# Prologue reordered so the first batch's token mixing precedes the qkv and projection weight transposes, with score tiles and token products interleaved differently in the batch loop

A Trainium2 kernel in raw Bass, reviewed for correctness before it was run.

## The reference

~~~python
import numpy as np
import jax
import jax.numpy as jnp
def _softmax(x, axis=-1):
    return jax.nn.softmax(x, axis=axis)
def _gelu(x):
    return jax.nn.gelu(x, approximate=True)
def _silu(x):
    return jax.nn.silu(x)
def _sigmoid(x):
    return jax.nn.sigmoid(x)
def _layernorm(x, axis=-1, eps=1e-05):
    m = jnp.mean(x, axis=axis, keepdims=True)
    v = jnp.var(x, axis=axis, keepdims=True)
    return (x - m) / jnp.sqrt(v + eps)
def _scatter_add(tgt, idx, src, axis=0):
    return tgt.at[idx].add(src)
def _segment_sum(src, seg, n):
    return jax.ops.segment_sum(src, seg, n)
kernel_name = 'mk_vit_tower_d1_tok_img1024_r4_d5178e'
def setup_inputs(seed: int=0):
    np.random.seed(seed)
    _w = jnp.asarray
    def _rec_inputs():
        import jax
        import jax.numpy as jnp
        _rk = jax.random.key(seed)
        x = -0.000125008 + 0.999885 * jax.random.normal(jax.random.fold_in(_rk, 1), (4, 512, 256, 4), jnp.float32)
        return x
    x = _rec_inputs()
    def _L0_tok_setup():
        import jax, jax.numpy as jnp
        import numpy as np
        key = jax.random.key(seed)
        k1, k2, k3 = jax.random.split(key, 3)
        B, H, I, O, Dp1 = (4, 512, 256, 256, 4)
        x = jax.random.normal(k1, (B, H, I, Dp1), dtype=jnp.float32)
        weight = 0.1 * jax.random.normal(k2, (O, Dp1), dtype=jnp.float32)
        weighted_sum = 0.1 * jax.random.normal(k3, (O, I), dtype=jnp.float32)
        return {'x': x, 'weight': weight, 'weighted_sum': weighted_sum}
    _L0_tok_all = _L0_tok_setup()
    _L0_tok_in = {k: v for k, v in _L0_tok_all.items() if k in ('weight', 'weighted_sum')}
    del _L0_tok_all
    def _L0_attn_setup():
        import jax, jax.numpy as jnp
        import numpy as np
        DIM = 256
        HEADS = 16
        HEAD_DIM = DIM // HEADS
        K = 13
        NS = K // 2
        SCALE = HEAD_DIM ** (-0.5)
        key = jax.random.key(seed)
        ks = jax.random.split(key, 5)
        B, L = (2, 1024)
        x = jax.random.normal(ks[0], (B, L, DIM), jnp.float32)
        qkv_w = jax.random.normal(ks[1], (3 * DIM, DIM), jnp.float32) * 0.02
        qkv_b = jnp.zeros((3 * DIM,), jnp.float32)
        rpb = jax.random.normal(ks[2], (HEADS, 2 * K - 1), jnp.float32) * 0.02
        proj_w = jax.random.normal(ks[3], (DIM, DIM), jnp.float32) * 0.02
        proj_b = jnp.zeros((DIM,), jnp.float32)
        return dict(x=x, qkv_w=qkv_w, qkv_b=qkv_b, rpb=rpb, proj_w=proj_w, proj_b=proj_b)
    _L0_attn_all = _L0_attn_setup()
    _L0_attn_in = {k: v for k, v in _L0_attn_all.items() if k in ('qkv_w', 'qkv_b', 'rpb', 'proj_w', 'proj_b')}
    del _L0_attn_all
    def _L0_ffn_setup():
        import jax, jax.numpy as jnp
        import numpy as np
        DM = 256
        NEXPERTS = 32
        EXPERTSETS = 4
        EXPERTSIZE = 32
        BATCH, SEQ = (4, 512)
        key = jax.random.key(seed)
        k0, k1, k2, k3 = jax.random.split(key, 4)
        scale = 0.02
        x = jax.random.normal(k0, (BATCH, SEQ, DM), jnp.float32)
        controller = jax.random.normal(k1, (DM, NEXPERTS, EXPERTSETS), jnp.float32) * scale
        f1 = jax.random.normal(k2, (DM, NEXPERTS, EXPERTSETS, EXPERTSIZE), jnp.float32) * scale
        bias = jnp.zeros((NEXPERTS, EXPERTSETS, EXPERTSIZE), jnp.float32)
        f2 = jax.random.normal(k3, (NEXPERTS, EXPERTSETS, EXPERTSIZE, DM), jnp.float32) * scale
        return {'x': x, 'controller': controller, 'f1': f1, 'bias': bias, 'f2': f2}
    _L0_ffn_all = _L0_ffn_setup()
    _L0_ffn_in = {k: v for k, v in _L0_ffn_all.items() if k in ('controller', 'f1', 'bias', 'f2')}
    del _L0_ffn_all
    return {'x': x, 'L0_tok_weight': _L0_tok_in['weight'], 'L0_tok_weighted_sum': _L0_tok_in['weighted_sum'], 'L0_attn_qkv_w': _L0_attn_in['qkv_w'], 'L0_attn_qkv_b': _L0_attn_in['qkv_b'], 'L0_attn_rpb': _L0_attn_in['rpb'], 'L0_attn_proj_w': _L0_attn_in['proj_w'], 'L0_attn_proj_b': _L0_attn_in['proj_b'], 'L0_ffn_controller': _L0_ffn_in['controller'], 'L0_ffn_f1': _L0_ffn_in['f1'], 'L0_ffn_bias': _L0_ffn_in['bias'], 'L0_ffn_f2': _L0_ffn_in['f2']}
def reference(x, L0_tok_weight, L0_tok_weighted_sum, L0_attn_qkv_w, L0_attn_qkv_b, L0_attn_rpb, L0_attn_proj_w, L0_attn_proj_b, L0_ffn_controller, L0_ffn_f1, L0_ffn_bias, L0_ffn_f2):
    import jax
    import jax.numpy as jnp
    def _L0_tok_ref(x, weight, weighted_sum):
        import jax, jax.numpy as jnp
        import numpy as np
        return jnp.einsum('bhid,oi,od->bho', x, weighted_sum, weight)
    def _L0_attn_ref(x, qkv_w, qkv_b, rpb, proj_w, proj_b):
        import jax, jax.numpy as jnp
        import numpy as np
        DIM = 256
        HEADS = 16
        HEAD_DIM = DIM // HEADS
        K = 13
        NS = K // 2
        SCALE = HEAD_DIM ** (-0.5)
        B, L, C = x.shape
        qkv = (x @ qkv_w.T + qkv_b).reshape(B, L, 3, HEADS, HEAD_DIM).transpose(2, 0, 3, 1, 4)
        q, k, v = (qkv[0] * SCALE, qkv[1], qkv[2])
        i = jnp.arange(L)
        ni = jnp.clip(i - NS, 0, L - K)
        pi = NS + jnp.where(i < NS, NS - i, 0) + jnp.where(i + NS >= L, L - i - 1 - NS, 0)
        j = jnp.arange(K)
        nbr = ni[:, None] + j[None, :]
        bidx = pi[:, None] + j[None, :]
        kg = k[:, :, nbr, :]
        vg = v[:, :, nbr, :]
        attn = jnp.einsum('bhld,bhlkd->bhlk', q, kg) + rpb[:, bidx][None]
        attn = jax.nn.softmax(attn, axis=-1)
        out = jnp.einsum('bhlk,bhlkd->bhld', attn, vg)
        out = out.transpose(0, 2, 1, 3).reshape(B, L, C)
        return out @ proj_w.T + proj_b
    def _L0_ffn_ref(x, controller, f1, bias, f2):
        import jax, jax.numpy as jnp
        import numpy as np
        DM = 256
        NEXPERTS = 32
        EXPERTSETS = 4
        EXPERTSIZE = 32
        BATCH, SEQ = (4, 512)
        B, L, d = x.shape
        t = controller.shape[1]
        g = L // t
        grouped = x.reshape(B, g, t, d)
        logits = jnp.einsum('bgtd,des->bgtes', grouped, controller)
        tie = jnp.linspace(0.0, 1e-06, t, dtype=logits.dtype).reshape(t, 1, 1)
        logits = logits + tie
        perm = (logits == jnp.max(logits, axis=-3, keepdims=True)).astype(x.dtype)
        perm = jax.lax.stop_gradient(perm)
        dispatched = jnp.einsum('bgtd,bgtes->bgesd', grouped, perm)
        inner = jax.nn.relu(jnp.einsum('bgesd,desf->bgesf', dispatched, f1) + bias)
        intermediate = jnp.einsum('bgesf,esfd->bgesd', inner, f2)
        out = jnp.einsum('bgesd,bgtes->bgtd', intermediate, perm)
        return out.reshape(B, L, d)
    h = _L0_tok_ref(x, L0_tok_weight, L0_tok_weighted_sum)
    h = h + _L0_attn_ref(_layernorm(h, axis=-1), L0_attn_qkv_w, L0_attn_qkv_b, L0_attn_rpb, L0_attn_proj_w, L0_attn_proj_b)
    h = h + _L0_ffn_ref(_layernorm(h, axis=-1), L0_ffn_controller, L0_ffn_f1, L0_ffn_bias, L0_ffn_f2)
    return h
_drawn_inputs = setup_inputs
def setup_inputs(seed=0):
    import zlib
    import numpy as np
    out = dict(_drawn_inputs(seed))
    spreads = {'L0_attn_qkv_b': (0.0, 0.1), 'L0_attn_proj_b': (0.0, 0.1), 'L0_ffn_bias': (0.0, 0.1)}
    factors = {'L0_attn_rpb': 7.167}
    for name, (base, spread) in spreads.items():
        noise = np.random.default_rng([zlib.crc32(name.encode()), seed]).standard_normal(out[name].shape)
        drawn = base * np.exp(spread * noise) if base else spread * noise
        out[name] = jnp.asarray(drawn.astype(out[name].dtype))
    for name, factor in factors.items():
        out[name] = (out[name] * factor).astype(out[name].dtype)
    return out
~~~

## The kernel before

This version passed the check below.

Parts that the change does not touch are left out, as marked.

~~~python
from contextlib import ExitStack
import numpy as np
import concourse.bass as bass
from concourse import mybir
F32 = mybir.dt.float32
F32R = mybir.dt.float32r
ALU = mybir.AluOpType
ACT = mybir.ActivationFunctionType
AX = mybir.AxisListType
P = 128
BATCH, SEQ, C, TAPS = 4, 512, 256, 4
TILES = SEQ // P
NT = BATCH * TILES
KIN = C * TAPS
HEADS, HD, WIN = 16, 16, 13
RPB = 2 * WIN - 1
BLK = 16
KEYS = 32
NBLK = SEQ // BLK
MASKED = -1.0e38
EPS = 1e-5
GROUP = 32
NG = BATCH * SEQ // GROUP
EXPERTS, FF = 128, 32
ROUND = 8
PREP = (5, 4)
HIGH0 = (4, 3)
SBUF_FROM, SBUF_TO = 2 * 1024, 229344
def key_base(blk):
    return min(max(BLK * blk - 8, 0), SEQ - KEYS)
def neighbourhood(blk, q):
    query = BLK * blk + q
    first = min(max(query - WIN // 2, 0), SEQ - WIN)
    return first - key_base(blk), first - query + WIN - 1
def build(nc, x, w_taps, w_sum, qkv_w, qkv_b, rpb, proj_w, proj_b, controller, f1, f_bias, f2, ties, out):
    x_d = x.rearrange("b (t p) i d -> (b t) p (i d)", p=P)
# ... lines 37 to 39 left out
    v_scratch = nc.dram_tensor("v_scratch", [SEQ, C], F32, kind="Internal").ap()
    tab_scratch = nc.dram_tensor("tab_scratch", [3, 2, BLK, 8, KEYS], F32, kind="Internal").ap()
    with ExitStack() as ctx:
        ctx.enter_context(nc.allow_non_contiguous_dma(reason="small weights and windows"))
        def sem(name):
            return ctx.enter_context(nc.semaphore(name))
        bank = [ctx.enter_context(nc.psum_tensor(f"bank{i}", [P, 512], F32)) for i in range(8)]
# ... lines 47 to 128 left out
        ctl_loaded = sem("ctl_loaded")
        w_mixed, q_consts = sem("w_mixed"), sem("q_consts")
        high_done = [sem(f"high_done{i}") for i in range(2)]
        ctl_high_done, ctl_split = sem("ctl_high_done"), sem("ctl_split")
        x_high_done = sem("x_high_done")
        tab_masked, tab_loaded, tab_spread = sem("tab_masked"), sem("tab_loaded"), sem("tab_spread")
        bd_zeroed, half_set = sem("bd_zeroed"), sem("half_set")
        stat_done, aggr_done, eps_added, rstd_ready = (sem(n) for n in ("stat_done", "aggr_done", "eps_added", "rstd_ready"))
        xn_ready, h_biased = sem("xn_ready"), sem("h_biased")
        k_spread, v_written, v_spread = sem("k_spread"), sem("v_written"), sem("v_spread")
        max_done, shifted, exp_done, sum_done, inv_done = (sem(n) for n in ("max_done", "shifted", "exp_done", "sum_done", "inv_done"))
        even_done, att_scaled = sem("even_done"), sem("att_scaled")
        h2_kept, stat2_done, aggr2_done, eps2_added, rstd2_ready = (sem(n) for n in ("h2_kept", "stat2_done", "aggr2_done", "eps2_added", "rstd2_ready"))
        xn2_ready, xn2_kept = sem("xn2_ready"), sem("xn2_kept")
        gmax_done, perm_done = sem("gmax_done"), sem("perm_done")
        cur_ready = sem("cur_ready")
        f1_loaded = [sem(f"f1_loaded{i}") for i in range(4)]
        f2_loaded = sem("f2_loaded")
        inner_zeroed, inner_spread_a, inner_spread_v = sem("inner_zeroed"), sem("inner_spread_a"), sem("inner_spread_v")
        y_stored = [sem(f"y_stored{i}") for i in range(4)]
        block = ctx.enter_context(nc.Block())
        def high_in(b):
            return 5 + 6 * b
        def jobs_in(b):
            return 5 + 8 * b, 4 + 9 * b, 4 + 8 * b, 2 + 3 * b
        END01, END2, END3, ENDW = 32, 36, 32, 12
        XN_TURNED = 31 + 2
        def perm_job(t):
            return PREP[t % 2] + 31 + t // 2 + (1 if t >= 4 else 0)
        MIX0 = [PREP[0] + END01 + 8, PREP[1] + END01 + 8, END2, END3] + [ENDW + 8 + 2, ENDW + 8 + 2, ENDW + 8, ENDW + 8]
        COMB0 = [n + 4 for n in MIX0]
        @block.sync
        def _(sp):
            def load_x(b, waits):
                for t in range(TILES):
                    if waits is not None:
                        sp.wait_ge(copied[1], waits + t + 1)
                    sp.dma_start(x_sb[:, t, :], x_d[4 * b + t, :, :] if isinstance(b, int) else
                                 x_d[bass.ds(4 * b + t, 1), :, :].rearrange("a p n -> (a p) n")).then_inc(x_loaded[t], 16)
            def spread_kv(b, jw, j2, j3, first):
                for i in (6, 7):
                    sp.wait_ge(copied[i], jw + 1)
                for g in range(4):
                    sp.dma_start(k_bd[32 * g:32 * g + 32, :, g, :], kT[32 * g:32 * g + 32, :, :]).then_inc(k_spread, 16)
                sp.wait_ge(copied[2], j2)
                sp.wait_ge(copied[3], j3)
# ... lines 175 to 178 left out
                for g in range(4):
# ... lines 180 to 184 left out
                    sp.dma_start(v4[:, 0:NBLK:NBLK - 1, :], edges).then_inc(v_spread, 16)
            sp.dma_start(w_sum_sb[:, :, :], w_sum.rearrange("(o p) i -> p o i", p=P)).then_inc(tok_w_loaded, 16)
            sp.dma_start(w_taps_sb[:, :, :], w_taps.rearrange("(o p) d -> p o d", p=P)).then_inc(tok_w_loaded, 16)
            load_x(0, None)
            sp.dma_start(qkv_sb[:, :, :], qkv_w.rearrange("(r p) c -> p r c", p=P)).then_inc(qkv_w_loaded, 16)
            for r in range(2):
                for a in range(2):
# ... lines 192 to 220 left out
                        sp.dma_start(dst, src).then_inc(tab_loaded, 16)
                        runs += 1
                    q += n
            sp.wait_ge(tab_loaded, 16 * (1 + runs))
            for quad in range(4):
                sp.dma_start(bias_tab[:, quad, :], bass.AP(tab_scratch.tensor, 32 * 256, [[0, 4], [256, 32], [1, 256]])).then_inc(tab_spread, 16)
            sp.wait_ge(tab_spread, 64)
            sp.dma_start(bias_tab[0:32, 0, :], bass.AP(tab_scratch.tensor, 0, [[256, 32], [1, 256]])).then_inc(tab_spread, 16)
            sp.dma_start(bias_tab[96:128, 3, :], bass.AP(tab_scratch.tensor, 2 * 32 * 256, [[256, 32], [1, 256]])).then_inc(tab_spread, 16)
            load_x(1, PREP[1])
            sp.wait_ge(bd_zeroed, 2)
            spread_kv(0, 0, 4, 4, True)
            with sp.Fori(0, 2) as b:
                j01, j2, j3, jw = jobs_in(b)
                load_x(b + 2, PREP[1] + j01)
                spread_kv(b + 1, jw + 1, j2 + 8, j3 + 8, False)
            j01, j2, j3, jw = jobs_in(2)
            sp.wait_ge(filled[2], j2 + 2)
            sp.wait_ge(filled[3], j3 + 2)
# ... lines 240 to 259 left out
        def _(pe):
            def room(i, job):
                if not (isinstance(job, int) and job == 0):
                    pe.wait_ge(copied[i], job)
            def turn4(i, job, sources):
                room(i, job)
                n = 0
                for s in sources:
                    k, m = s.shape[0], int(np.prod(s.shape[1:]))
                    last = nc.tensor.transpose(bank[i][0:m, n:n + k], s, ident[0:k, 0:k])
                    n += k
                last.then_inc(filled[i], 1)
            def products(out, terms):
                passes = [(lh, rh) for lh, ll, rh, rl in terms] + [(lh, rl) for lh, ll, rh, rl in terms] + \
                         [(ll, rh) for lh, ll, rh, rl in terms]
                for n, (lhs, rhs) in enumerate(passes):
                    last = nc.tensor.matmul(out, lhs, rhs, start=(n == 0), stop=(n == len(passes) - 1))
                return last
            def weights():
                pe.wait_ge(ident_ready, 1)
                pe.wait_ge(w_mixed, 2)
                for n in range(4):
                    turn4(n % 2, n // 2, [w_mix[:, :, :, :].rearrange("p o i d -> p o (i d)")[:, o, k * P:(k + 1) * P]
                                          for k in (2 * n, 2 * n + 1) for o in range(2)])
                pe.wait_ge(qkv_w_loaded, 96)
                for n in range(3):
                    turn4(n % 2, 2 + n // 2, [qkv_sb[:, r, k * P:(k + 1) * P] for r in (2 * n, 2 * n + 1) for k in range(2)])
                turn4(1, 3, [proj_sb[:, o, a * P:(a + 1) * P] for a in range(2) for o in range(2)])
                turn4(0, 4, [f_bias_sb[0:32, :]])
            def turn_x(b, t, j01):
                pe.wait_ge(x_loaded[t], 16 * (b + 1))
                for i in range(2):
                    turn4(i, PREP[i] + j01 + t, [x_sb[:, t, (4 * i + k) * P:(4 * i + k + 1) * P] for k in range(4)])
            def token_products(t, j01, j2, j3):
                i, j = (2, j2) if t % 2 == 0 else (3, j3)
                pe.wait_ge(copied[0], PREP[0] + j01 + t + 1)
                pe.wait_ge(copied[1], PREP[1] + j01 + t + 1)
                room(i, j + t // 2)
                s = t % 2
                products(bank[i][:, 0:C], [(xT_high[:, s, k, :], xT_low[:, s, k, :], w_tok_high[:, k, :], w_tok_low[:, k, :])
                                           for k in range(8)]).then_inc(filled[i], 1)
            def turn_xn(b, j01, ready, rows=xn, first=0):
                pe.wait_ge(ready, 4 * (b + 1))
                for i in range(2):
                    turn4(i, PREP[i] + j01, [rows[:, first + t, i * P:(i + 1) * P] for t in range(TILES)])
            def wide(r, j01, jw):
                if r == 2:
                    for i in range(2):
                        pe.wait_ge(copied[i], PREP[i] + j01 + 1)
                room(4 + r, jw)
                products(bank[4 + r][:, :], [(w_qkv_high[:, k, r * P:(r + 1) * P], w_qkv_low[:, k, r * P:(r + 1) * P],
                                              xnT_high[:, k, :], xnT_low[:, k, :]) for k in range(2)]).then_inc(filled[4 + r], 1)
            def value_rows(t, j2, j3):
                i, j = (2, j2) if t % 2 == 0 else (3, j3)
                room(i, j + t // 2)
                products(bank[i][:, 0:C], [(xnT_high[:, k, t * P:(t + 1) * P], xnT_low[:, k, t * P:(t + 1) * P],
                                            w_qkv_high[:, k, 2 * C:3 * C], w_qkv_low[:, k, 2 * C:3 * C])
                                           for k in range(2)]).then_inc(filled[i], 1)
            def scores(b, jw):
                pe.wait_ge(k_spread, 64 * (b + 1))
                for i in (4, 5):
                    pe.wait_ge(copied[i], jw)
                for t in range(TILES):
                    room(4 + t, jw)
                    for n in range(4):
                        for c in range(4):
                            blk, half = 8 * t + 4 * (n // 2) + c, n % 2
                            last = nc.tensor.matmul(bank[4 + t][32 * c:32 * c + 32, n * P:(n + 1) * P],
                                                    q_eo[:, half, blk, :, :].rearrange("p a q -> p (a q)"),
                                                    k_bd[:, half, :, key_base(blk):key_base(blk) + KEYS],
                                                    start=True, stop=True, tile_position=(0, 32 * c))
                    last.then_inc(filled[4 + t], 1)
            def turn_probs(b, t, j01):
                pe.wait_ge(exp_done, 4 * b + t + 1)
                turn4(t % 2, PREP[t % 2] + j01 + t // 2, [score[:, t, n, :] for n in range(4)])
            def values(b, t, j01, jw):
                pe.wait_ge(copied[t % 2], PREP[t % 2] + j01 + t // 2 + 1)
                if t == 0:
                    pe.wait_ge(v_spread, 128 * (b + 1))
# ... lines 339 to 346 left out
            def turn_att(b, t, j2):
                pe.wait_ge(att_scaled, 4 * b + t + 1)
                turn4(2, j2 + t, [att[:, t, n, :] for n in range(2)])
            def out_proj(t, j2, j3):
                pe.wait_ge(copied[2], j2 + t + 1)
                room(3, j3 + t)
                for a in range(2):
                    last = nc.tensor.matmul(bank[3][:, 0:C], attT[:, t % 2, a, :], w_proj[:, a, :], start=(a == 0), stop=(a == 1))
                last.then_inc(filled[3], 1)
            def route(b, j01, j2):
                for i in range(2):
                    pe.wait_ge(copied[i], PREP[i] + j01 + 1)
                room(2, j2)
                products(bank[2][:, :], [(ctl_high[:, k, :], ctl_low[:, k, :], xnT_high[:, k, :], xnT_low[:, k, :])
                                         for k in range(2)]).then_inc(filled[2], 1)
            weights()
            pe.wait_ge(copied[0], PREP[0])
            pe.wait_ge(copied[1], PREP[1])
            for t in range(TILES):
                turn_x(0, t, 0)
                if t:
                    token_products(t - 1, 0, 0, 0)
            token_products(3, 0, 0, 0)
            turn_xn(0, 4, xn_ready)
            for r in (2, 3, 0, 1):
                wide(r, 4, 0)
            for t in range(TILES):
                value_rows(t, 2, 2)
            scores(0, 1)
            with pe.Fori(0, 3) as b:
                j01, j2, j3, jw = jobs_in(b)
                ja, j2a, j3a = j01 + 4, j2 + 2, j3 + 2
                turn_x(b + 1, 0, j01)
                turn_x(b + 1, 1, j01)
                token_products(0, j01, j2, j3)
                turn_x(b + 1, 2, j01)
                token_products(1, j01, j2, j3)
                turn_x(b + 1, 3, j01)
                turn_probs(b, 0, ja)
                token_products(2, j01, j2, j3)
                turn_probs(b, 1, ja)
                values(b, 0, ja, jw)
                token_products(3, j01, j2, j3)
                turn_probs(b, 2, ja)
                values(b, 1, ja, jw)
                turn_att(b, 0, j2a)
                turn_probs(b, 3, ja)
                values(b, 2, ja, jw)
                turn_att(b, 1, j2a)
                out_proj(0, j2a, j3a)
                values(b, 3, ja, jw)
                turn_xn(b + 1, ja + 2, xn_ready)
                turn_att(b, 2, j2a)
                out_proj(1, j2a, j3a)
                wide(2, ja + 2, jw + 1)
                turn_att(b, 3, j2a)
                out_proj(2, j2a, j3a)
                wide(3, ja + 2, jw + 1)
                out_proj(3, j2a, j3a)
                wide(0, ja + 2, jw + 1)
                wide(1, ja + 2, jw + 1)
                for t in range(TILES):
                    value_rows(t, j2 + 6, j3 + 6)
                turn_xn(b, ja + 3, xn2_ready)
                route(b, ja + 3, j2 + 8)
                scores(b + 1, jw + 2)
            turn_probs(3, 0, 29)
            turn_probs(3, 1, 29)
            values(3, 0, 29, 11)
            turn_probs(3, 2, 29)
            values(3, 1, 29, 11)
            turn_att(3, 0, 31)
            turn_probs(3, 3, 29)
            values(3, 2, 29, 11)
            turn_att(3, 1, 31)
# ... lines 422 to 425 left out
            def turn_perm(t):
                if t % TILES == 0:
                    pe.wait_ge(perm_done, t // TILES + 1)
                turn4(t % 2, perm_job(t), [permT[:, t * P:(t + 1) * P]])
            def dispatch(t):
                pe.wait_ge(copied[t % 2], perm_job(t) + 1)
# ... lines 432 to 530 left out
        def batch_of(tensor, b):
            return tensor[:, bass.ds(4 * b, 4), :]
        def tile_of(tensor, n):
            return tensor[:, bass.ds(n, 1), :].rearrange("p a c -> p (a c)")
        def flat(ap):
            return ap.rearrange("p a b -> p (a b)")
        @block.scalar
        def _(act):
            def take(i, job, dst, src):
                act.wait_ge(filled[i], job + 1)
                nc.scalar.copy(dst, src).then_inc(copied[i], 1)
            def high(i, job, dst):
                act.wait_ge(filled[i], job + 1)
                nc.scalar.copy(dst, bank[i][:, :]).then_inc(high_done[i], 1)
            def take_x(t, j01, j2, j3):
                if t >= 2:
                    act.wait_ge(filled[2 + t % 2], (j2, j3)[t % 2] + 1)
                for i in range(2):
                    high(i, PREP[i] + j01 + t, flat(xT_high[:, t % 2, 4 * i:4 * i + 4, :]))
            def exps(b, t):
                act.wait_ge(shifted, 4 * b + t + 1)
                nc.scalar.activation(score[:, t, :, :], score[:, t, :, :], ACT.Exp).then_inc(exp_done, 1)
            def take_xn(j01):
                for i in range(2):
                    high(i, PREP[i] + j01, xnT_high[:, i, :])
            def queries(half, jw):
                act.wait_ge(filled[4 + half], jw + 1)
                for a in range(2):
                    last = nc.scalar.activation(q_eo[:, half, :, a, :], bank[4 + half].rearrange("p (n q) -> p n q", q=BLK), ACT.Identity,
                                                bias=q_bias[:, half, a:a + 1], scale=q_scale[:, a:a + 1])
                last.then_inc(copied[4 + half], 1)
            def probs(t, j01, jw):
                if t >= 2:
                    act.wait_ge(filled[4 + t - 2], jw + 1)
                take(t % 2, PREP[t % 2] + j01 + t // 2, flat(probT[:, t % 2, :, :]), bank[t % 2][:, :])
            def evens(t, jw):
                act.wait_ge(filled[4 + t], jw + 1)
                if t >= 2:
                    act.wait_ge(copied[4 + t - 2], jw + 1)
                nc.scalar.mul(even[:, t % 2, :].rearrange("p (n d) -> p n d", d=HD),
                              bank[4 + t].rearrange("p (n a d) -> p n a d", a=2, d=HD)[:, :, 0, :],
                              parity[:, 0:1]).then_inc(even_done, 1)
            for n in range(4):
                high(n % 2, n // 2, flat(w_tok_high[:, 2 * n:2 * n + 2, :]))
            for n in range(3):
                act.wait_ge(filled[n % 2], 3 + n // 2)
                weights_qkv(bank[n % 2], [w_qkv_high], n, lambda dst, src: nc.scalar.copy(dst[0], src)).then_inc(high_done[n % 2], 1)
            take(1, 3, flat(w_proj[:, :, :]), bank[1][:, :])
            take(0, 4, f_biasT[:, :], bank[0][:, 0:32])
            act.wait_ge(ctl_loaded, 16)
            nc.scalar.copy(ctl_high[:, :, :], ctl_sb[:, :, :]).then_inc(ctl_high_done, 1)
            for t in range(TILES):
                take_x(t, 0, 0, 0)
            take_xn(4)
            act.wait_ge(q_consts, 3)
            queries(0, 0)
            queries(1, 0)
            with act.Fori(0, 3) as b:
                j01, j2, j3, jw = jobs_in(b)
                ja = j01 + 4
                take_x(0, j01, j2, j3)
                take_x(1, j01, j2, j3)
                exps(b, 0)
                take_x(2, j01, j2, j3)
                exps(b, 1)
                take_x(3, j01, j2, j3)
                exps(b, 2)
                probs(0, ja, jw)
                exps(b, 3)
                probs(1, ja, jw)
                evens(0, jw)
                probs(2, ja, jw)
                evens(1, jw)
                probs(3, ja, jw)
                evens(2, jw)
# ... lines 606 to 622 left out
            def take_dispatched(s, job, groups):
                for half in range(2):
                    k = 4 + 2 * s + half
                    act.wait_ge(filled[k], ENDW + job + 1)
                    nc.scalar.copy(dispT[:, half, :, groups], bank[k].rearrange("p (c e) -> p e c", c=4)).then_inc(copied[k], 1)
            for t in range(3):
                take_dispatched(t % 2, t // 2, slice(4 * t, 4 * t + 4))
            take_xn(XN_TURNED)
            take_dispatched(1, 1, slice(12, 16))
            with act.Fori(2, NT // 2) as i2:
                for s in range(2):
                    take_dispatched(s, i2, bass.ds(8 * i2 + 4 * s, 4))
            for u in (0, 1):
                spread_inner(act, u, (0, 1), inner_spread_a)
            for u in range(ROUND):
                for i in (0, 2):
                    take_mixed(act, nc.scalar.copy, u, i)
                if u + 2 < ROUND:
                    spread_inner(act, u + 2, (0, 1), inner_spread_a)
            with act.Fori(0, NT // 2) as i2:
                for s in range(2):
                    act.wait_ge(filled[2 + s], COMB0[2 + s] + i2)
                    take(4 * s, COMB0[4 * s] + i2, flat(mixed[:, s, 0:2, :]), bank[4 * s][:, :])
        @block.vector
        def _(dve):
            def low(i, n, dst, high_part):
                dve.wait_ge(high_done[i], n + 1)
                nc.vector.tensor_tensor(dst, bank[i][:, :], high_part.bitcast(F32), ALU.subtract).then_inc(copied[i], 1)
            def take_x(t, n):
                for i in range(2):
                    ks = slice(4 * i, 4 * i + 4)
                    low(i, HIGH0[i] + n + t, flat(xT_low[:, t % 2, ks, :]), flat(xT_high[:, t % 2, ks, :]))
            def keep_h(b, t, j2, j3):
                i, j = (2, j2) if t % 2 == 0 else (3, j3)
                if t == 0 and not (isinstance(b, int) and b == 0):
                    dve.wait_ge(h_biased, 4 * b)
                dve.wait_ge(filled[i], j + t // 2 + 1)
                nc.vector.bn_stats(stat[:, t, :], bank[i][:, 0:C]).then_inc(stat_done, 1)
                nc.vector.tensor_copy(h1[:, t, :], bank[i][:, 0:C]).then_inc(copied[i], 1)
            def variance(b, stats, stats_done, m_v, aggregated, v_eps, added):
                dve.wait_ge(stats_done, 4 * (b + 1))
# ... lines 664 to 668 left out
            def normalise(b, rows, m_v, inv, inv_ready, done, dst):
                dve.wait_ge(inv_ready, b + 1)
                for t in range(TILES):
                    nc.vector.tensor_scalar(dst[:, t, :], rows[:, t, :], m_v[:, t, 0:1], inv[:, t:t + 1],
                                            ALU.subtract, ALU.mult).then_inc(done, 1)
            def first_variance(b, j2, j3):
                dve.wait_ge(copied[2], j2 + 2)
                dve.wait_ge(copied[3], j3 + 2)
                variance(b, stat, stat_done, mean_var, aggr_done, var_eps, eps_added)
            def first_norm(b):
                normalise(b, h1, mean_var, rstd, rstd_ready, xn_ready, xn)
# ... lines 680 to 682 left out
            def keys(b, half, jw, first):
                if half == 0 and not first:
                    dve.wait_ge(k_spread, 64 * b)
                    dve.wait_ge(v_written, 16 * b)
                dve.wait_ge(filled[6 + half], jw + 1)
# ... lines 688 to 695 left out
            def row_maxima(b, t, jw):
                dve.wait_ge(filled[4 + t], jw + 1)
                lo = 0 if t == 0 else 2 if t == 3 else 1
                nc.vector.tensor_tensor(flat(score[:, t, :, :]), bank[4 + t][:, :],
                                        flat(bias_tab[:, lo:lo + 2, :]), ALU.add).then_inc(copied[4 + t], 1)
                dve.wait_ge(copied[4 + t], jw + 1)
                nc.vector.tensor_reduce(row_max[:, t, :], rows_of(t), AX.X, ALU.max).then_inc(max_done, 1)
# ... lines 703 to 707 left out
            def odds(b, t):
                dve.wait_ge(even_done, 4 * b + t + 1)
                nc.vector.scalar_tensor_tensor(
                    out=att[:, t, :, :].rearrange("p n (m d) -> p (n m) d", d=HD),
                    in0=bank[4 + t].rearrange("p (n a d) -> p n a d", a=2, d=HD)[:, :, 1, :], scalar=parity[:, 1:2],
                    in1=even[:, t % 2, :].rearrange("p (n d) -> p n d", d=HD), op0=ALU.mult, op1=ALU.add).then_inc(copied[4 + t], 1)
            def turned(t, j2, j3):
                if t >= 2:
# ... lines 716 to 731 left out
            def route(b, j2):
# ... lines 733 to 735 left out
                nc.vector.tensor_tensor(by_group, bank[2].rearrange("p (g t) -> p g t", t=GROUP),
                                        tie[:, :].unsqueeze(1).broadcast_to([P, groups, GROUP]), ALU.add).then_inc(copied[2], 1)
                dve.wait_ge(copied[2], j2 + 1)
                nc.vector.tensor_reduce(gmax[:, :], by_group, AX.X, ALU.max).then_inc(gmax_done, 1)
                dve.wait_ge(gmax_done, b + 1)
                nc.vector.tensor_tensor(permT[:, bass.ds(SEQ * b, SEQ)].rearrange("p (g t) -> p g t", t=GROUP), by_group,
                                        gmax[:, :].unsqueeze(2).broadcast_to([P, groups, GROUP]), ALU.is_equal).then_inc(perm_done, 1)
            nc.vector.memset(tab_fill[:, :], MASKED).then_inc(tab_masked, 1)
            nc.vector.memset(minus_half[:, :], -0.5).then_inc(half_set, 1)
            dve.wait_ge(tok_w_loaded, 32)
            for o in range(2):
                nc.vector.tensor_tensor(w_mix[:, o, :, :], w_sum_sb[:, o, :].unsqueeze(2).broadcast_to([P, C, TAPS]),
                                        w_taps_sb[:, o, :].unsqueeze(1).broadcast_to([P, C, TAPS]), ALU.mult).then_inc(w_mixed, 1)
            dve.wait_ge(ident_ready, 1)
            nc.vector.tensor_reduce(parity[:, :], ident[:, :].rearrange("p (c a q) -> p a c q", c=4, a=2), AX.XY, ALU.add).then_inc(masks_ready, 1)
            nc.vector.tensor_reduce(quarter[:, :], ident[:, :].rearrange("p (c q) -> p c q", c=4), AX.X, ALU.add).then_inc(masks_ready, 1)
            for n in range(4):
                ks = slice(2 * n, 2 * n + 2)
                low(n % 2, n // 2, flat(w_tok_low[:, ks, :]), flat(w_tok_high[:, ks, :]))
            for n in range(3):
                dve.wait_ge(high_done[n % 2], 3 + n // 2)
                weights_qkv(bank[n % 2], [w_qkv_low, w_qkv_high], n, lambda dst, src: nc.vector.tensor_tensor(
                    dst[0], src, dst[1].bitcast(F32), ALU.subtract)).then_inc(copied[n % 2], 1)
            for t in range(TILES):
                take_x(t, 0)
                if t:
                    keep_h(0, t - 1, 0, 0)
            keep_h(0, 3, 0, 0)
            first_variance(0, 0, 0)
            dve.wait_ge(ctl_high_done, 1)
            nc.vector.tensor_tensor(ctl_low[:, :, :], ctl_sb[:, :, :], ctl_high[:, :, :].bitcast(F32), ALU.subtract).then_inc(ctl_split, 1)
            dve.wait_ge(masks_ready, 2)
            dve.wait_ge(vec_loaded, 80)
            nc.vector.tensor_scalar(q_scale[:, :], parity[:, :], HD ** -0.5, None, ALU.mult).then_inc(q_consts, 1)
            dve.wait_ge(q_consts, 1)
            for half in range(2):
                nc.vector.tensor_scalar(q_bias[:, half, :], q_scale[:, :], qkv_bc[:, half:half + 1], None, ALU.mult).then_inc(q_consts, 1)
            first_norm(0)
            take_xn(4)
            for half in range(2):
                keys(0, half, 0, True)
            for t in range(TILES):
                value_rows(t, 2, 2)
            dve.wait_ge(tab_spread, 96)
            with dve.Fori(0, 3) as b:
                j01, j2, j3, jw = jobs_in(b)
                n, j2a, j3a = high_in(b), j2 + 2, j3 + 2
                take_x(0, n)
                row_maxima(b, 0, jw - 1)
                take_x(1, n)
                row_maxima(b, 1, jw - 1)
                keep_h(b + 1, 0, j2, j3)
                take_x(2, n)
                row_maxima(b, 2, jw - 1)
                keep_h(b + 1, 1, j2, j3)
                take_x(3, n)
                row_maxima(b, 3, jw - 1)
                row_sums(b, 0)
                keep_h(b + 1, 2, j2, j3)
                row_sums(b, 1)
                row_sums(b, 2)
                odds(b, 0)
                keep_h(b + 1, 3, j2, j3)
                first_variance(b + 1, j2, j3)
                row_sums(b, 3)
# ... lines 801 to 838 left out
            def dispatch_operands(t):
# ... lines 840 to 845 left out
                nc.vector.tensor_tensor(perm_bd[:, t % 2, :, :], bank[t % 2][:, 0:P].unsqueeze(1).broadcast_to([P, 4, P]),
                                        quarter[:, :].unsqueeze(2).broadcast_to([P, 4, P]), ALU.mult).then_inc(copied[t % 2], 1)
            dispatch_operands(0)
            residual(3, 2, 28)
# ... lines 850 to 875 left out
            def take_turned(s, job):
                k = s % 2
                dve.wait_ge(filled[2 + k], COMB0[2 + k] + job)
                dve.wait_ge(filled[4 * k + 1], COMB0[4 * k + 1] + job + 1)
                nc.vector.tensor_copy(flat(mixed[:, k, 2:4, :]), bank[4 * k + 1][:, :]).then_inc(copied[4 * k + 1], 1)
            def add_experts(s, tile, job, stored):
                k = s % 2
# ... lines 883 to 899 left out
        def _(pool):
            nc.gpsimd.memset(ident[:, :], 0.0).then_inc(ident_zero, 1)
            pool.wait_ge(ident_zero, 1)
            nc.gpsimd.affine_select(out=ident[:, :], in_=ident[:, :], compare_op=ALU.not_equal, fill=1.0, base=0,
                                    pattern=[[-1, P]], channel_multiplier=1).then_inc(ident_ready, 1)
            def power(b, sem_in, src, dst, sem_out):
                pool.wait_ge(sem_in, b + 1)
                nc.gpsimd.tensor_tensor(dst[:, :], src[:, :], minus_half[:, :], ALU.pow).then_inc(sem_out, 1)
            def add_bias(b):
                for t in range(TILES):
                    nc.gpsimd.tensor_tensor(tile_of(h, 4 * b + t), h1[:, t, :], p_bias[:, :], ALU.add).then_inc(h_biased, 1)
            def shift(b, t):
                pool.wait_ge(max_done, 4 * b + t + 1)
                rows = score[:, t, :, :].rearrange("p n (g r) -> p (n g) r", r=KEYS)
                nc.gpsimd.tensor_tensor(rows, rows, row_max[:, t, :].unsqueeze(2).broadcast_to([P, 16, KEYS]),
                                        ALU.subtract).then_inc(shifted, 1)
            def scale(b, t, jw):
                pool.wait_ge(copied[4 + t], jw + 1)
                pool.wait_ge(inv_done, 4 * b + t + 1)
                rows = att[:, t, :, :].rearrange("p n (m d) -> p (n m) d", d=HD)
                nc.gpsimd.tensor_tensor(rows, rows, row_inv[:, t, :].unsqueeze(2).broadcast_to([P, 16, HD]),
                                        ALU.mult).then_inc(att_scaled, 1)
            def keep(b):
                pool.wait_ge(xn2_ready, 4 * (b + 1))
                nc.gpsimd.tensor_copy(batch_of(xn2, b), xn[:, :, :]).then_inc(xn2_kept, 1)
                nc.gpsimd.tensor_copy(batch_of(h, b), h2[:, :, :]).then_inc(h2_kept, 1)
            pool.wait_ge(copied[0], PREP[0])
            pool.wait_ge(copied[1], PREP[1])
            nc.gpsimd.memset(v_bd[:, :, :, :, :], 0.0).then_inc(bd_zeroed, 1)
            pool.wait_ge(vec_loaded, 80)
            pool.wait_ge(half_set, 1)
            power(0, eps_added, var_eps, rstd, rstd_ready)
            pool.wait_ge(ctl_split, 1)
            pool.wait_ge(tab_loaded, 16)
            nc.gpsimd.memset(k_bd[:, :, :, :], 0.0).then_inc(bd_zeroed, 1)
            add_bias(0)
            with pool.Fori(0, 3) as b:
                j01, j2, j3, jw = jobs_in(b)
                for t in range(TILES):
                    shift(b, t)
                scale(b, 0, jw)
                power(b + 1, eps_added, var_eps, rstd, rstd_ready)
                for t in range(1, TILES):
                    scale(b, t, jw)
                add_bias(b + 1)
                power(b, eps2_added, var_eps2, rstd2, rstd2_ready)
                keep(b)
            for t in range(TILES):
                shift(3, t)
            def high_part(t):
                if t >= 4:
                    pool.wait_ge(filled[5 + 2 * (t % 2)], ENDW + (t - 4) // 2 + 1)
                nc.gpsimd.tensor_copy(x_cur_high[:, t % 4, :], xn2[:, t, :]).then_inc(x_high_done, 1)
            pool.wait_ge(filled[7], ENDW - 1)
            pool.wait_ge(v_written, 16 * BATCH)
            pool.wait_ge(xn2_kept, BATCH - 1)
            high_part(0)
            high_part(1)
# ... lines 958 to 962 left out
            for t in range(4, NT):
                if t == NT - TILES:
                    pool.wait_ge(xn2_ready, 4 * BATCH)
                high_part(t)
            pool.wait_ge(perm_done, BATCH)
            nc.gpsimd.memset(inner_bd[:, :, :, :, :], 0.0).then_inc(inner_zeroed, 1)
_IN = ["x", "L0_tok_weight", "L0_tok_weighted_sum", "L0_attn_qkv_w", "L0_attn_qkv_b", "L0_attn_rpb", "L0_attn_proj_w",
       "L0_attn_proj_b", "L0_ffn_controller", "L0_ffn_f1", "L0_ffn_bias", "L0_ffn_f2"]
def kernel(**inputs):
# ... lines 972 to 976 left out
    for name in _IN:
        arrays[name] = np.ascontiguousarray(inputs[name])
        args.append(nc.dram_tensor(name, arrays[name].shape, mybir.dt.from_np(arrays[name].dtype), kind="ExternalInput").ap())
    args.append(nc.dram_tensor("ties", (GROUP,), F32, kind="ExternalInput").ap())
    args.append(nc.dram_tensor("out", (BATCH, SEQ, C), F32, kind="ExternalOutput").ap())
# ... lines 982 to 985 left out
~~~

## The change

The prologue now turns only the token-mixing weights before it starts on batch 0; the qkv, projection and FFN-bias transposes fill gaps behind the token products. `w_mix` is built in four column chunks, so the first transposes start after a quarter of the product. In the batch loop, token products 2 and 3 move ahead of some attention work, and the score tiles are spread around the second layernorm's transpose and routing so that TensorE has work while it would otherwise wait. GpSimd computes the first rstd before the large zeroing memsets, since the first normalise depends on it.

~~~diff
--- before.py
+++ after.py
@@ -22,8 +22,9 @@
 GROUP = 32
 NG = BATCH * SEQ // GROUP
 EXPERTS, FF = 128, 32
 ROUND = 8
+X0 = (2, 2)
 PREP = (5, 4)
 HIGH0 = (4, 3)
 SBUF_FROM, SBUF_TO = 2 * 1024, 229344
 def key_base(blk):
@@ -148,8 +149,10 @@
         y_stored = [sem(f"y_stored{i}") for i in range(4)]
         block = ctx.enter_context(nc.Block())
         def high_in(b):
             return 5 + 6 * b
+        def after(base, n):
+            return base[0] + n, base[1] + n
         def jobs_in(b):
             return 5 + 8 * b, 4 + 9 * b, 4 + 8 * b, 2 + 3 * b
         END01, END2, END3, ENDW = 32, 36, 32, 12
         XN_TURNED = 31 + 2
@@ -226,9 +229,9 @@
                 sp.dma_start(bias_tab[:, quad, :], bass.AP(tab_scratch.tensor, 32 * 256, [[0, 4], [256, 32], [1, 256]])).then_inc(tab_spread, 16)
             sp.wait_ge(tab_spread, 64)
             sp.dma_start(bias_tab[0:32, 0, :], bass.AP(tab_scratch.tensor, 0, [[256, 32], [1, 256]])).then_inc(tab_spread, 16)
             sp.dma_start(bias_tab[96:128, 3, :], bass.AP(tab_scratch.tensor, 2 * 32 * 256, [[256, 32], [1, 256]])).then_inc(tab_spread, 16)
-            load_x(1, PREP[1])
+            load_x(1, X0[1])
             sp.wait_ge(bd_zeroed, 2)
             spread_kv(0, 0, 4, 4, True)
             with sp.Fori(0, 2) as b:
                 j01, j2, j3, jw = jobs_in(b)
@@ -274,27 +277,25 @@
                          [(ll, rh) for lh, ll, rh, rl in terms]
                 for n, (lhs, rhs) in enumerate(passes):
                     last = nc.tensor.matmul(out, lhs, rhs, start=(n == 0), stop=(n == len(passes) - 1))
                 return last
-            def weights():
+            def turn_token_weights():
                 pe.wait_ge(ident_ready, 1)
-                pe.wait_ge(w_mixed, 2)
                 for n in range(4):
+                    pe.wait_ge(w_mixed, 2 * (n + 1))
                     turn4(n % 2, n // 2, [w_mix[:, :, :, :].rearrange("p o i d -> p o (i d)")[:, o, k * P:(k + 1) * P]
                                           for k in (2 * n, 2 * n + 1) for o in range(2)])
+            def turn_qkv_weights(n):
                 pe.wait_ge(qkv_w_loaded, 96)
-                for n in range(3):
-                    turn4(n % 2, 2 + n // 2, [qkv_sb[:, r, k * P:(k + 1) * P] for r in (2 * n, 2 * n + 1) for k in range(2)])
-                turn4(1, 3, [proj_sb[:, o, a * P:(a + 1) * P] for a in range(2) for o in range(2)])
-                turn4(0, 4, [f_bias_sb[0:32, :]])
-            def turn_x(b, t, j01):
+                turn4(n % 2, X0[n % 2] + TILES + n // 2, [qkv_sb[:, r, k * P:(k + 1) * P] for r in (2 * n, 2 * n + 1) for k in range(2)])
+            def turn_x(b, t, base):
                 pe.wait_ge(x_loaded[t], 16 * (b + 1))
                 for i in range(2):
-                    turn4(i, PREP[i] + j01 + t, [x_sb[:, t, (4 * i + k) * P:(4 * i + k + 1) * P] for k in range(4)])
-            def token_products(t, j01, j2, j3):
+                    turn4(i, base[i] + t, [x_sb[:, t, (4 * i + k) * P:(4 * i + k + 1) * P] for k in range(4)])
+            def token_products(t, base, j2, j3):
                 i, j = (2, j2) if t % 2 == 0 else (3, j3)
-                pe.wait_ge(copied[0], PREP[0] + j01 + t + 1)
-                pe.wait_ge(copied[1], PREP[1] + j01 + t + 1)
+                pe.wait_ge(copied[0], base[0] + t + 1)
+                pe.wait_ge(copied[1], base[1] + t + 1)
                 room(i, j + t // 2)
                 s = t % 2
                 products(bank[i][:, 0:C], [(xT_high[:, s, k, :], xT_low[:, s, k, :], w_tok_high[:, k, :], w_tok_low[:, k, :])
                                            for k in range(8)]).then_inc(filled[i], 1)
@@ -314,13 +315,14 @@
                 room(i, j + t // 2)
                 products(bank[i][:, 0:C], [(xnT_high[:, k, t * P:(t + 1) * P], xnT_low[:, k, t * P:(t + 1) * P],
                                             w_qkv_high[:, k, 2 * C:3 * C], w_qkv_low[:, k, 2 * C:3 * C])
                                            for k in range(2)]).then_inc(filled[i], 1)
-            def scores(b, jw):
-                pe.wait_ge(k_spread, 64 * (b + 1))
-                for i in (4, 5):
-                    pe.wait_ge(copied[i], jw)
-                for t in range(TILES):
+            def scores(b, jw, tiles):
+                if 0 in tiles:
+                    pe.wait_ge(k_spread, 64 * (b + 1))
+                    for i in (4, 5):
+                        pe.wait_ge(copied[i], jw)
+                for t in tiles:
                     room(4 + t, jw)
                     for n in range(4):
                         for c in range(4):
                             blk, half = 8 * t + 4 * (n // 2) + c, n % 2
@@ -358,36 +360,43 @@
                     pe.wait_ge(copied[i], PREP[i] + j01 + 1)
                 room(2, j2)
                 products(bank[2][:, :], [(ctl_high[:, k, :], ctl_low[:, k, :], xnT_high[:, k, :], xnT_low[:, k, :])
                                          for k in range(2)]).then_inc(filled[2], 1)
-            weights()
-            pe.wait_ge(copied[0], PREP[0])
-            pe.wait_ge(copied[1], PREP[1])
-            for t in range(TILES):
-                turn_x(0, t, 0)
-                if t:
-                    token_products(t - 1, 0, 0, 0)
-            token_products(3, 0, 0, 0)
+            turn_token_weights()
+            turn_x(0, 0, X0)
+            turn_x(0, 1, X0)
+            token_products(0, X0, 0, 0)
+            turn_x(0, 2, X0)
+            token_products(1, X0, 0, 0)
+            turn_x(0, 3, X0)
+            token_products(2, X0, 0, 0)
+            turn_qkv_weights(0)
+            turn_qkv_weights(1)
+            token_products(3, X0, 0, 0)
+            turn_qkv_weights(2)
+            turn4(1, PREP[1] + 3, [proj_sb[:, o, a * P:(a + 1) * P] for a in range(2) for o in range(2)])
+            turn4(0, PREP[0] + 3, [f_bias_sb[0:32, :]])
             turn_xn(0, 4, xn_ready)
             for r in (2, 3, 0, 1):
                 wide(r, 4, 0)
             for t in range(TILES):
                 value_rows(t, 2, 2)
-            scores(0, 1)
+            scores(0, 1, range(TILES))
             with pe.Fori(0, 3) as b:
                 j01, j2, j3, jw = jobs_in(b)
                 ja, j2a, j3a = j01 + 4, j2 + 2, j3 + 2
-                turn_x(b + 1, 0, j01)
-                turn_x(b + 1, 1, j01)
-                token_products(0, j01, j2, j3)
-                turn_x(b + 1, 2, j01)
-                token_products(1, j01, j2, j3)
-                turn_x(b + 1, 3, j01)
+                x_jobs = after(PREP, j01)
+                turn_x(b + 1, 0, x_jobs)
+                turn_x(b + 1, 1, x_jobs)
+                token_products(0, x_jobs, j2, j3)
+                turn_x(b + 1, 2, x_jobs)
+                token_products(1, x_jobs, j2, j3)
+                turn_x(b + 1, 3, x_jobs)
+                token_products(2, x_jobs, j2, j3)
                 turn_probs(b, 0, ja)
-                token_products(2, j01, j2, j3)
                 turn_probs(b, 1, ja)
+                token_products(3, x_jobs, j2, j3)
                 values(b, 0, ja, jw)
-                token_products(3, j01, j2, j3)
                 turn_probs(b, 2, ja)
                 values(b, 1, ja, jw)
                 turn_att(b, 0, j2a)
                 turn_probs(b, 3, ja)
@@ -406,11 +415,13 @@
                 wide(0, ja + 2, jw + 1)
                 wide(1, ja + 2, jw + 1)
                 for t in range(TILES):
                     value_rows(t, j2 + 6, j3 + 6)
+                scores(b + 1, jw + 2, (0,))
                 turn_xn(b, ja + 3, xn2_ready)
+                scores(b + 1, jw + 2, (1, 2))
                 route(b, ja + 3, j2 + 8)
-                scores(b + 1, jw + 2)
+                scores(b + 1, jw + 2, (3,))
             turn_probs(3, 0, 29)
             turn_probs(3, 1, 29)
             values(3, 0, 29, 11)
             turn_probs(3, 2, 29)
@@ -541,13 +552,13 @@
                 nc.scalar.copy(dst, src).then_inc(copied[i], 1)
             def high(i, job, dst):
                 act.wait_ge(filled[i], job + 1)
                 nc.scalar.copy(dst, bank[i][:, :]).then_inc(high_done[i], 1)
-            def take_x(t, j01, j2, j3):
+            def take_x(t, base, j2, j3):
                 if t >= 2:
                     act.wait_ge(filled[2 + t % 2], (j2, j3)[t % 2] + 1)
                 for i in range(2):
-                    high(i, PREP[i] + j01 + t, flat(xT_high[:, t % 2, 4 * i:4 * i + 4, :]))
+                    high(i, base[i] + t, flat(xT_high[:, t % 2, 4 * i:4 * i + 4, :]))
             def exps(b, t):
                 act.wait_ge(shifted, 4 * b + t + 1)
                 nc.scalar.activation(score[:, t, :, :], score[:, t, :, :], ACT.Exp).then_inc(exp_done, 1)
             def take_xn(j01):
@@ -571,30 +582,30 @@
                               bank[4 + t].rearrange("p (n a d) -> p n a d", a=2, d=HD)[:, :, 0, :],
                               parity[:, 0:1]).then_inc(even_done, 1)
             for n in range(4):
                 high(n % 2, n // 2, flat(w_tok_high[:, 2 * n:2 * n + 2, :]))
+            for t in range(TILES):
+                take_x(t, X0, 0, 0)
             for n in range(3):
-                act.wait_ge(filled[n % 2], 3 + n // 2)
+                act.wait_ge(filled[n % 2], X0[n % 2] + TILES + n // 2 + 1)
                 weights_qkv(bank[n % 2], [w_qkv_high], n, lambda dst, src: nc.scalar.copy(dst[0], src)).then_inc(high_done[n % 2], 1)
-            take(1, 3, flat(w_proj[:, :, :]), bank[1][:, :])
-            take(0, 4, f_biasT[:, :], bank[0][:, 0:32])
+            take(1, PREP[1] + 3, flat(w_proj[:, :, :]), bank[1][:, :])
+            take(0, PREP[0] + 3, f_biasT[:, :], bank[0][:, 0:32])
             act.wait_ge(ctl_loaded, 16)
             nc.scalar.copy(ctl_high[:, :, :], ctl_sb[:, :, :]).then_inc(ctl_high_done, 1)
-            for t in range(TILES):
-                take_x(t, 0, 0, 0)
             take_xn(4)
             act.wait_ge(q_consts, 3)
             queries(0, 0)
             queries(1, 0)
             with act.Fori(0, 3) as b:
                 j01, j2, j3, jw = jobs_in(b)
                 ja = j01 + 4
-                take_x(0, j01, j2, j3)
-                take_x(1, j01, j2, j3)
+                take_x(0, after(PREP, j01), j2, j3)
+                take_x(1, after(PREP, j01), j2, j3)
                 exps(b, 0)
-                take_x(2, j01, j2, j3)
+                take_x(2, after(PREP, j01), j2, j3)
                 exps(b, 1)
-                take_x(3, j01, j2, j3)
+                take_x(3, after(PREP, j01), j2, j3)
                 exps(b, 2)
                 probs(0, ja, jw)
                 exps(b, 3)
                 probs(1, ja, jw)
@@ -647,12 +658,12 @@
         def _(dve):
             def low(i, n, dst, high_part):
                 dve.wait_ge(high_done[i], n + 1)
                 nc.vector.tensor_tensor(dst, bank[i][:, :], high_part.bitcast(F32), ALU.subtract).then_inc(copied[i], 1)
-            def take_x(t, n):
+            def take_x(t, base):
                 for i in range(2):
                     ks = slice(4 * i, 4 * i + 4)
-                    low(i, HIGH0[i] + n + t, flat(xT_low[:, t % 2, ks, :]), flat(xT_high[:, t % 2, ks, :]))
+                    low(i, base[i] + t, flat(xT_low[:, t % 2, ks, :]), flat(xT_high[:, t % 2, ks, :]))
             def keep_h(b, t, j2, j3):
                 i, j = (2, j2) if t % 2 == 0 else (3, j3)
                 if t == 0 and not (isinstance(b, int) and b == 0):
                     dve.wait_ge(h_biased, 4 * b)
@@ -742,27 +753,33 @@
                                         gmax[:, :].unsqueeze(2).broadcast_to([P, groups, GROUP]), ALU.is_equal).then_inc(perm_done, 1)
             nc.vector.memset(tab_fill[:, :], MASKED).then_inc(tab_masked, 1)
             nc.vector.memset(minus_half[:, :], -0.5).then_inc(half_set, 1)
             dve.wait_ge(tok_w_loaded, 32)
-            for o in range(2):
-                nc.vector.tensor_tensor(w_mix[:, o, :, :], w_sum_sb[:, o, :].unsqueeze(2).broadcast_to([P, C, TAPS]),
-                                        w_taps_sb[:, o, :].unsqueeze(1).broadcast_to([P, C, TAPS]), ALU.mult).then_inc(w_mixed, 1)
+            quart = C // 4
+            for n in range(4):
+                for o in range(2):
+                    cols = slice(quart * n, quart * (n + 1))
+                    nc.vector.tensor_tensor(w_mix[:, o, cols, :], w_sum_sb[:, o, cols].unsqueeze(2).broadcast_to([P, quart, TAPS]),
+                                            w_taps_sb[:, o, :].unsqueeze(1).broadcast_to([P, quart, TAPS]), ALU.mult).then_inc(w_mixed, 1)
             dve.wait_ge(ident_ready, 1)
             nc.vector.tensor_reduce(parity[:, :], ident[:, :].rearrange("p (c a q) -> p a c q", c=4, a=2), AX.XY, ALU.add).then_inc(masks_ready, 1)
             nc.vector.tensor_reduce(quarter[:, :], ident[:, :].rearrange("p (c q) -> p c q", c=4), AX.X, ALU.add).then_inc(masks_ready, 1)
             for n in range(4):
                 ks = slice(2 * n, 2 * n + 2)
                 low(n % 2, n // 2, flat(w_tok_low[:, ks, :]), flat(w_tok_high[:, ks, :]))
-            for n in range(3):
-                dve.wait_ge(high_done[n % 2], 3 + n // 2)
+            def qkv_weights(n):
+                dve.wait_ge(high_done[n % 2], X0[n % 2] + TILES + n // 2 + 1)
                 weights_qkv(bank[n % 2], [w_qkv_low, w_qkv_high], n, lambda dst, src: nc.vector.tensor_tensor(
                     dst[0], src, dst[1].bitcast(F32), ALU.subtract)).then_inc(copied[n % 2], 1)
             for t in range(TILES):
-                take_x(t, 0)
+                take_x(t, X0)
                 if t:
                     keep_h(0, t - 1, 0, 0)
+            qkv_weights(0)
+            qkv_weights(1)
             keep_h(0, 3, 0, 0)
             first_variance(0, 0, 0)
+            qkv_weights(2)
             dve.wait_ge(ctl_high_done, 1)
             nc.vector.tensor_tensor(ctl_low[:, :, :], ctl_sb[:, :, :], ctl_high[:, :, :].bitcast(F32), ALU.subtract).then_inc(ctl_split, 1)
             dve.wait_ge(masks_ready, 2)
             dve.wait_ge(vec_loaded, 80)
@@ -779,17 +796,17 @@
             dve.wait_ge(tab_spread, 96)
             with dve.Fori(0, 3) as b:
                 j01, j2, j3, jw = jobs_in(b)
                 n, j2a, j3a = high_in(b), j2 + 2, j3 + 2
-                take_x(0, n)
+                take_x(0, after(HIGH0, n))
                 row_maxima(b, 0, jw - 1)
-                take_x(1, n)
+                take_x(1, after(HIGH0, n))
                 row_maxima(b, 1, jw - 1)
                 keep_h(b + 1, 0, j2, j3)
-                take_x(2, n)
+                take_x(2, after(HIGH0, n))
                 row_maxima(b, 2, jw - 1)
                 keep_h(b + 1, 1, j2, j3)
-                take_x(3, n)
+                take_x(3, after(HIGH0, n))
                 row_maxima(b, 3, jw - 1)
                 row_sums(b, 0)
                 keep_h(b + 1, 2, j2, j3)
                 row_sums(b, 1)
@@ -922,14 +939,14 @@
             def keep(b):
                 pool.wait_ge(xn2_ready, 4 * (b + 1))
                 nc.gpsimd.tensor_copy(batch_of(xn2, b), xn[:, :, :]).then_inc(xn2_kept, 1)
                 nc.gpsimd.tensor_copy(batch_of(h, b), h2[:, :, :]).then_inc(h2_kept, 1)
-            pool.wait_ge(copied[0], PREP[0])
-            pool.wait_ge(copied[1], PREP[1])
+            pool.wait_ge(half_set, 1)
+            power(0, eps_added, var_eps, rstd, rstd_ready)
+            pool.wait_ge(copied[0], PREP[0] + TILES)
+            pool.wait_ge(copied[1], PREP[1] + TILES)
             nc.gpsimd.memset(v_bd[:, :, :, :, :], 0.0).then_inc(bd_zeroed, 1)
             pool.wait_ge(vec_loaded, 80)
-            pool.wait_ge(half_set, 1)
-            power(0, eps_added, var_eps, rstd, rstd_ready)
             pool.wait_ge(ctl_split, 1)
             pool.wait_ge(tab_loaded, 16)
             nc.gpsimd.memset(k_bd[:, :, :, :], 0.0).then_inc(bd_zeroed, 1)
             add_bias(0)
~~~

## The check

The check is the build for the chip, then a run in the instruction-level simulator with its race detector on. The run must end, and the outputs must be finite and agree with the reference within bounds. The ways it can end:

A. it passes
B. a data race: two accesses to the same memory (SBUF, PSUM or DRAM) that nothing orders, a PSUM bank conflict among them
C. a semaphore race: a wait that different increments can meet, or an increment or clear that is not ordered with a wait and can change what the wait sees
D. deadlock or hang: instructions wait on each other for ever, whether the build finds the cycle, the simulator stops, or the run times out
E. NaN or inf turns up in an output or on the way
F. wrong values: finite, but they differ from the reference by more than the check allows
G. a read of memory that was never written or still holds another tile's data, or an access out of bounds
H. the build refuses the kernel: no space, an operand or instruction that the hardware rules do not allow, or a check of the builder such as low-precision accumulation
I. the chip stops the program with an error

## The review, before the run

**Banks 0 and 1, job numbers.** The new prologue order gives these jobs:
- Token weights take jobs 0 and 1 on each bank.
- x takes `X0[i] + t`, which is 2 to 5 on each bank.
- qkv n=0 is bank 0 job 6, n=1 is bank 1 job 6, and n=2 is bank 0 job 7.
- proj is bank 1 job `PREP[1] + 3` = 7, and f_bias is bank 0 job `PREP[0] + 3` = 8.

The totals are 9 and 8, so `turn_xn(0, 4, xn_ready)` at jobs 9 and 8 follows without a gap. The loop's `PREP + j01` is unchanged.

**`high_done`.** Bank 0 counts 2 + 4 + 2 = 8 and bank 1 counts 2 + 4 + 1 = 7. That equals `HIGH0 + 4`, which `take_xn(4)` expects. VectorE's `low(i, base[i] + t, ...)` with X0 waits for 3 to 6. `qkv_weights` waits for 7, 7 and 8. ScalarE's `filled` waits for qkv are also 7, 7 and 8. All match.

**Prologue cycles.**
- `turn_x(0, 3)` needs `copied` ≥ 5, from VectorE's `take_x(2)`. That sits behind `keep_h(0, 0)`, which needs only product 0.
- qkv 0 and 1 need `copied` ≥ 6, from `take_x(3)`. That sits behind `keep_h(0, 1)`, which needs product 1.
- Product 3 needs `copied[3]` ≥ 1, from `keep_h(0, 1)`.
- qkv 2 needs `copied[0]` ≥ 7, from VectorE's `qkv_weights(0)`, which precedes `keep_h(0, 3)`.
- f_bias needs `copied[0]` ≥ 8, from `qkv_weights(2)`, which comes before VectorE waits on `ctl_high_done`.

No cycle appears.

**Removed TensorE waits on PREP.** Token products wait for `base[i] + t + 1` ≥ 3 on both banks, so all four `w_tok` parts are finished. `wide(2)` waits for 10 and 9, after every qkv and proj copy.

**`w_mix` chunks.** Columns k = 2n, 2n+1 of the flattened (i d) axis are i = 64n to 64n+63, exactly `cols` with `quart` = 64. Two increments per chunk match `2 * (n + 1)`. Later writes touch other bytes.

**x buffers.** `load_x(1, X0[1])` waits until bank 1 job 2+t is copied, and TensorE turned bank 0's half of the tile earlier. Slots of `xT_high` and `xT_low` are still guarded by `filled[2 + t % 2]` at t ≥ 2.

**GpSimd.** `power(0, ...)` needs `half_set` and `eps_added`, and neither depends on later GpSimd work. The `v_bd` memset now waits for 9 and 8, after the last raw-weight transpose. The old condition, all weights consumed, is therefore kept if `v_bd` overlays them. `spread_kv(0)` still waits for `bd_zeroed` 2.

**Loop, token products.** Product 2 needs `keep_h(b+1, 0)` and `take_x(2)`; product 3 needs `keep_h(b+1, 1)` and `take_x(3)`. On VectorE these precede anything that needs probs or values of this trip. Moving the products earlier only helps `keep_h(b+1, 2)` and `keep_h(b+1, 3)`.

**Loop, scores.** Banks 4 to 7 still take values, wide and scores in that order, three jobs per trip. Tile 0 carries the `k_spread` and query waits, and the later tiles follow in program order. Each score matmul is its own start/stop group, so the transposes and route between them disturb nothing. Tile 3 remains last, so GpSimd's `filled[7]` ≥ `ENDW - 1` still implies that route and all scores are done.

**Least trust.** `scores(b + 1, jw + 2, (0,))` now blocks TensorE before `turn_xn(b, ja + 3, xn2_ready)`. If ScalarE ran its second `take_xn` before `queries`, or VectorE its second `take_xn` before `keys`, the kernel would hang. Those loop lines are not shown. The visible prologue has `take_xn`, then queries on ScalarE, and `take_xn`, keys, value rows on VectorE. TensorE's old order also filled banks 4 to 7 and all value rows before the second transpose. SP issues the k DMAs before its v waits. The natural order is safe.

The second doubt is an unseen SBUF overlay of `xT` or `h1` on `qkv_sb` or `proj_sb`, which are now read later. A rough size count fits with only `v_bd` and `k_bd` overlaying the raw weights.

**Numerics.** The order of passes inside `products` is unchanged.

Chances: A 86%, B 4%, C 1%, D 5%, E 0.5%, F 1.5%, G 1%, H 1%, I 0%.
Forecast: A.

## The result

The version passed the check.

## Why

The change renumbers prologue jobs and moves TensorE work. It holds because every count moved with its job, and because the shown queues have no backward wait.

**Banks 0 and 1.** `room` waits for `copied[i]` to equal the number of earlier jobs on that bank, so TensorE must issue jobs in ascending, gapless order.
- Bank 0 has token weights 0–1, x 2–5, qkv 6 and 7, and f_bias 8.
- Bank 1 has token weights 0–1, x 2–5, qkv 6, and proj 7.
- The totals are 9 and 8, which is `PREP` + 4, so `turn_xn(0, 4, xn_ready)` and the loop keep their old numbers.

Had `turn_x` kept `PREP`, its first `room` on bank 0 would have waited for 5 copies with only two earlier fills. TensorE would have hung (not run).

**`high_done`.** ScalarE posts 2 + 4 + 2 = 8 on bank 0 and 2 + 4 + 1 = 7 on bank 1. VectorE waits for 3 to 6 with `take_x(t, X0)`, then 7, 7 and 8 in `qkv_weights`. `HIGH0` + 4 is 8 and 7, so later uses of `HIGH0` still fit. A leftover `3 + n // 2` would have been met by x tiles 0 and 1, and VectorE could have subtracted before the qkv high part existed (not run).

**Prologue order.** qkv 0 and 1 need `take_x(3)`. Product 3 needs `keep_h(0, 1)`. qkv 2 needs `qkv_weights(0)`, which VectorE issues before `keep_h(0, 3)`. Each producer stands ahead of any VectorE wait on the later TensorE work. With `qkv_weights(0)` placed after `first_norm(0)`, VectorE would first reach `qkv_weights(2)`, whose `high_done[0]` wait needs qkv 2. As qkv 2 needs `copied[0]` at 7 from `qkv_weights(0)`, the engines would hang (not run).

**Dropped PREP waits on TensorE.** The first token product waits for 3 copies on each bank, so both token-weight jobs are finished there. `wide(2, ...)` waits for 10 and 9, beyond all qkv, proj and bias copies.

**`w_mix`.** Chunk n writes i from 64n to 64n+63, exactly the flattened 128-column blocks 2n and 2n+1. Two increments per chunk meet `2 * (n + 1)`. The old `pe.wait_ge(w_mixed, 2)` for all n would have let chunk 1 be read early, since its transpose is job 0 on bank 1 and has no `room` wait (not run). Chunks 2 and 3 also wait in `room` for copies that VectorE issues after all the chunks.

**GpSimd.** `power(0, ...)` needs `half_set` and `eps_added`, both from VectorE. In the lines shown, the GpSimd work that `eps_added` depends on is `ident_ready`, which GpSimd issues earlier. The `v_bd` memset now waits for 9 and 8, the new end of the weight copies. The old 5 and 4 would have been met during the x tiles. That would be a race if `v_bd` shares bytes with the raw weights, but the allocation lines are left out.

**Loop products.** Products 2 and 3 need `take_x(2)`, `take_x(3)`, `keep_h(b + 1, 0)` and `keep_h(b + 1, 1)`. On VectorE those stand before `row_sums`. ScalarE's `take_x(3)` follows `exps(b, 1)`, which needs row maxima 0 and 1 and GpSimd's shifts of them. VectorE issues both maxima before its own `take_x(3)`.

**Split scores.** Banks 4 to 7 still see values, wide, scores, three jobs per trip. Tile 0 carries the `k_spread` and query waits for the later tiles, which follow it in TensorE order. `filled[7]` reaches 1 + 1 + 9 = 11 = `ENDW - 1` at the last tile 3. Tile 3 still follows `route`, so that wait still covers the loop's routing. Moving tile 3 ahead of `route` would have lost this.

**Not settled.** TensorE now waits for queries and k before the second transpose. The ScalarE and VectorE lines that fix the matching order are left out. The pass shows that their order does not hang, not which lines ensure it. No timing is shown.

## On a chip

The pass does not show whether the high/low float32r products keep the same routing winner on a chip, where `ALU.is_equal` against the group maximum decides; this concern rests on the code alone, and nothing shown measures it. Whether the new order is faster on a chip is also not shown.

## The review in hindsight

The forecast was right. What decided it was writing out the new job list per bank, with totals 9 and 8, and then checking `high_done` at 8 and 7 against `HIGH0 + 4`. That reduced the renumbering to arithmetic and showed that the loop's job numbers stay as they were. The walk through `copied` waits in the prologue then closed the hang question for the visible prologue lines.

It also named the right weak spot: `scores(b + 1, jw + 2, (0,))` ahead of the second `turn_xn`. There it concluded "The natural order is safe" from the prologue's pattern. With the loop's own lines left out this was an inference rather than a check, and its 5% for D reflects that.

One real flaw is "A rough size count fits with only `v_bd` and `k_bd` overlaying the raw weights". No sizes are given, and the allocations are left out, so that sentence supports nothing. For `v_bd` the firmer support was the moved wait itself: `PREP[0] + TILES` and `PREP[1] + TILES` restore the old condition on the weight copies. For `xT` and `h1`, which the doubt was about, no line shown settles it before the run.

## What to carry to other kernels

When jobs on a shared bank are reordered under cumulative semaphores, list every job per bank with its new number. Check that each engine's waits use those numbers and that the totals at the seam with unchanged code are the same. A wait that stood for "all earlier work is done" must move with the work it covered, as the memset's wait did here, unless another wait is shown to cover that work, as with the dropped `PREP` waits on TensorE. When work is split or moved on one engine, check what later waits inferred from its last piece, as `filled[7]` does from score tile 3.
